# Reworked DMA loading of the context squares that feed the VectorE key transposes

A Trainium2 kernel in raw Bass, reviewed for correctness before it was run.

## The reference

~~~python
import numpy as np
import jax
import jax.numpy as jnp
def _softmax(x, axis=-1):
    return jax.nn.softmax(x, axis=axis)
def _gelu(x):
    return jax.nn.gelu(x, approximate=True)
def _silu(x):
    return jax.nn.silu(x)
def _sigmoid(x):
    return jax.nn.sigmoid(x)
def _layernorm(x, axis=-1, eps=1e-05):
    m = jnp.mean(x, axis=axis, keepdims=True)
    v = jnp.var(x, axis=axis, keepdims=True)
    return (x - m) / jnp.sqrt(v + eps)
def _scatter_add(tgt, idx, src, axis=0):
    return tgt.at[idx].add(src)
def _segment_sum(src, seg, n):
    return jax.ops.segment_sum(src, seg, n)
kernel_name = 'mk_flamingo_gated_d1_seqx_r4_fa5512'
def setup_inputs(seed: int=0):
    np.random.seed(seed)
    _w = jnp.asarray
    def _rec_inputs():
        import jax
        import jax.numpy as jnp
        _rk = jax.random.key(seed)
        x = -0.0003929 + 0.9999 * jax.random.normal(jax.random.fold_in(_rk, 1), (64, 256, 256), jnp.float32)
        _lenS = 256 - jax.random.randint(jax.random.fold_in(_rk, 7), (64,), 0, max(1, 256 // 4) + 1, jnp.int32)
        _lenS2 = 77 - jax.random.randint(jax.random.fold_in(_rk, 8), (64,), 0, max(1, 77 // 4) + 1, jnp.int32)
        _ctx_1024P = jax.random.normal(jax.random.fold_in(_rk, 11), (64, 16, 256), jnp.float32)
        _ctx_1024c = jax.random.dirichlet(jax.random.fold_in(_rk, 511), 0.3 * jnp.ones((16,), jnp.float32), (64, 77))
        _ctx_1024t = jnp.einsum('bsk,bkd->bsd', _ctx_1024c, _ctx_1024P)
        _ctx_1024t = _ctx_1024t * jax.lax.rsqrt(jnp.mean(jnp.square(_ctx_1024t)) + 1e-12) * 0.953939
        ctx_1024 = 2.81802e-05 + 1.00001 * (_ctx_1024t + 0.3 * jax.random.normal(jax.random.fold_in(_rk, 611), (64, 77, 256), jnp.float32))
        _validS = jnp.arange(256)[None, :] < _lenS[:, None]
        _validS2 = jnp.arange(77)[None, :] < _lenS2[:, None]
        _causal = jnp.tril(jnp.ones((256, 256), dtype=bool))
        mask_BxSxS2_ik0 = jnp.where(jnp.broadcast_to(_validS2[:, None, :], (64, 256, 77)), 0, 1).astype(jnp.int32)
        _g = jax.random.normal(jax.random.fold_in(_rk, 9001), (2, 1), jnp.float32)
        _g = jnp.sign(_g) * jnp.maximum(jnp.abs(_g), 1.0) + (_g == 0) * 1.0
        g_xattn = _g[0]
        g_ffn = _g[1]
        return (x, ctx_1024, mask_BxSxS2_ik0, g_xattn, g_ffn)
    x, ctx_1024, mask_BxSxS2_ik0, g_xattn, g_ffn = _rec_inputs()
    def _L0_xattn_setup():
        import jax, jax.numpy as jnp
        import numpy as np
        NEG = -1000000000.0
        key = jax.random.key(seed)
        k1, k2, k3, k4 = jax.random.split(key, 4)
        B, Sq, Sk, D = (8, 512, 512, 256)
        query = jax.random.normal(k1, (B, Sq, D), dtype=jnp.float32)
        memories = jax.random.normal(k2, (B, Sk, D), dtype=jnp.float32)
        mask = jax.random.randint(k3, (B, Sq, Sk), 0, 2).astype(jnp.int32)
        W = jax.random.normal(k4, (D, D), dtype=jnp.float32) * (1.0 / np.sqrt(D))
        b = jnp.zeros((D,), dtype=jnp.float32)
        return {'query': query, 'memories': memories, 'mask': mask, 'W': W, 'b': b}
    _L0_xattn_all = _L0_xattn_setup()
    _L0_xattn_in = {k: v for k, v in _L0_xattn_all.items() if k in ('W', 'b')}
    del _L0_xattn_all
    def _L0_ffn_setup():
        import jax, jax.numpy as jnp
        import numpy as np
        key = jax.random.key(seed)
        kx, kw = jax.random.split(key)
        x = jax.random.normal(kx, (32, 1024, 256), dtype=jnp.float32)
        weight = jax.random.normal(kw, (256, 256), dtype=jnp.float32) * 0.01
        return {'x': x, 'weight': weight}
    _L0_ffn_all = _L0_ffn_setup()
    _L0_ffn_in = {k: v for k, v in _L0_ffn_all.items() if k in ('weight',)}
    del _L0_ffn_all
    return {'x': x, 'ctx_1024': ctx_1024, 'mask_BxSxS2_ik0': mask_BxSxS2_ik0, 'g_xattn': g_xattn, 'g_ffn': g_ffn, 'L0_xattn_W': _L0_xattn_in['W'], 'L0_xattn_b': _L0_xattn_in['b'], 'L0_ffn_weight': _L0_ffn_in['weight']}
def reference(x, ctx_1024, mask_BxSxS2_ik0, g_xattn, g_ffn, L0_xattn_W, L0_xattn_b, L0_ffn_weight):
    import jax
    import jax.numpy as jnp
    def _L0_xattn_ref(query, memories, mask, W, b):
        import jax, jax.numpy as jnp
        import numpy as np
        NEG = -1000000000.0
        q = jnp.einsum('bsd,od->bso', query, W) + b
        add_mask = (1.0 - mask.astype(q.dtype)) * NEG
        attn_logits = jnp.einsum('bqd,bkd->bqk', q, memories) + add_mask
        attn_weights = jax.nn.softmax(attn_logits, axis=-1)
        attn_outputs = jnp.einsum('bqk,bkd->bqd', attn_weights, memories)
        return attn_outputs
    def _L0_ffn_ref(x, weight):
        import jax, jax.numpy as jnp
        import numpy as np
        b_weight = jnp.sign(weight)
        return jnp.einsum('bsi,oi->bso', x, b_weight)
    x = x + jnp.tanh(g_xattn[0]) * _L0_xattn_ref(_layernorm(x, axis=-1), ctx_1024, mask_BxSxS2_ik0, L0_xattn_W, L0_xattn_b)
    x = x + jnp.tanh(g_ffn[0]) * _L0_ffn_ref(_layernorm(x, axis=-1), L0_ffn_weight)
    return x
_drawn_inputs = setup_inputs
def setup_inputs(seed=0):
    import zlib
    import numpy as np
    out = dict(_drawn_inputs(seed))
    spreads = {'L0_xattn_b': (0.0, 0.1)}
    factors = {}
    for name, (base, spread) in spreads.items():
        noise = np.random.default_rng([zlib.crc32(name.encode()), seed]).standard_normal(out[name].shape)
        drawn = base * np.exp(spread * noise) if base else spread * noise
        out[name] = jnp.asarray(drawn.astype(out[name].dtype))
    for name, factor in factors.items():
        out[name] = (out[name] * factor).astype(out[name].dtype)
    return out
~~~

## The kernel before

This version passed the check below.

~~~python
from contextlib import ExitStack
import concourse.bass as bass
from concourse import mybir
F32 = mybir.dt.float32
F32R = mybir.dt.float32r
I32 = mybir.dt.int32
ALU = mybir.AluOpType
ACT = mybir.ActivationFunctionType
AX = mybir.AxisListType
P = 128
B = 32
N = 8
R = 4
AHEAD = 5
EPS = 1e-5
ROOT = 16.0
NEG = -1e9
DMA = 16
def flamingo_block(nc: bass.Bass, x: bass.AP, ctx: bass.AP, mask: bass.AP, g_xattn: bass.AP,
                   g_ffn: bass.AP, w_q: bass.AP, b_q: bass.AP, w_ffn: bass.AP, out: bass.AP):
    NB, S, D = x.shape
    K = ctx.shape[1]
    T = S // P
    C = D // P
    assert ROOT * ROOT == D and T == 2 and C == 2 and K <= P and NB % N == 0 and 2 * C * K <= 512 and T * D <= 512
    x_rows = x.rearrange("b (p j) d -> b p j d", j=T)
    out_rows = out.rearrange("b (p j) d -> b p j d", j=T)
    mask_pairs = mask.rearrange("b (p j) k -> p b j k", j=T)
    ctx_keys = ctx.rearrange("b k d -> k b d")
    G = P // B
    H = -(-2 * K // B)
    ctx_cols = ctx.rearrange("b k (i e) -> i (b k) e", i=G)
    wq_rows = w_q.rearrange("(p c) i -> p c i", c=C)
    with ExitStack() as stack:
        def sb(name, shape, dt=F32):
            return stack.enter_context(nc.sbuf_tensor(name, shape, dt))
        def ps(name, shape):
            return stack.enter_context(nc.psum_tensor(name, shape, F32))
        def sem(name):
            return stack.enter_context(nc.semaphore(name))
        ident = sb("ident", [P, P])
        ident_r = sb("ident_r", [P, P], F32R)
        wq_raw = sb("wq_raw", [P, C, D])
        wq_c = sb("wq_c", [P, C, D])
        wf_raw = sb("wf_raw", [P, C, D])
        wf_neg = sb("wf_neg", [P, C, D])
        wf_sign = sb("wf_sign", [P, C, D])
        wf_c = sb("wf_c", [P, C, D])
        wf_t = sb("wf_t", [P, C, D], F32R)
        row_sum = sb("row_sum", [P, 2 * C])
        row_mean = sb("row_mean", [P, 2 * C])
        bq_col = sb("bq_col", [P, C])
        g_raw = sb("g_raw", [P, 2])
        g_tanh = sb("g_tanh", [P, 2])
        gate_ffn = sb("gate_ffn", [P, T])
        minus_half = sb("minus_half", [P, 2, T])
        eps = sb("eps", [P, 2, T])
        one = sb("one", [P, T])
        first_exp = sb("first_exp", [P, T])
        wq_copy = sb("wq_copy", [P, D])
        x_in = sb("x_in", [P, N, T, D])
        mask_in = sb("mask_in", [P, N, T, K], I32)
        ctx_v = sb("ctx_v", [K, N, D])
        ctx_sq = sb("ctx_sq", [P, 2, H, B, C])
        ctx_t = sb("ctx_t", [P, 2, C, H * B])
        m_sb = sb("m_sb", [P, C, R, K])
        xs = sb("xs", [P, R, T, D])
        xs_r = sb("xs_r", [P, 2, T, D], F32R)
        x_t = sb("x_t", [P, 2, C, S])
        neg_mask = sb("neg_mask", [P, 2, T, K])
        neg_l = sb("neg_l", [P, 2, T, K])
        neg_max = sb("neg_max", [P, R, T])
        prob = sb("prob", [P, 2, T, K])
        prob_sum = sb("prob_sum", [P, R, T])
        recip = sb("recip", [P, R, T])
        p_t = sb("p_t", [K, 2, S])
        x1 = sb("x1", [P, R, T, D])
        x1_hi = sb("x1_hi", [P, 2, C, S], F32R)
        x1_lo = sb("x1_lo", [P, 2, C, S], F32R)
        st = sb("st", [P, R, 2, T, 3])
        ve = sb("ve", [P, R, 2, T])
        rstd = sb("rstd", [P, R, 2, T])
        mr1 = sb("mr1", [P, R, T])
        shift1 = sb("shift1", [P, R, T])
        c2 = sb("c2", [P, R, T])
        ffn_scaled = sb("ffn_scaled", [P, 2, D])
        y = sb("y", [P, R, T, D])
        xt_ps = ps("xt_ps", [P, C, S])
        ctx_ps = ps("ctx_ps", [P, 512])
        l_ps = ps("l_ps", [P, 512])
        pt_ps = ps("pt_ps", [P, 512])
        pv_ps = ps("pv_ps", [P, T, D])
        x1t_ps = ps("x1t_ps", [P, C, S])
        ffn_ps = [ps(f"ffn_ps{j}", [P, 512]) for j in range(T)]
        wq_loaded = sem("wq_loaded")
        bq_loaded = sem("bq_loaded")
        gates_loaded = sem("gates_loaded")
        wf_loaded = sem("wf_loaded")
        ident_ready = sem("ident_ready")
        half_ready = sem("half_ready")
        ident_r_ready = sem("ident_r_ready")
        gate_ready = sem("gate_ready")
        tanh_ready = sem("tanh_ready")
        prep_step = sem("prep_step")
        wq_mean_done = sem("wq_mean_done")
        wq_sum_done = sem("wq_sum_done")
        wq_ready = sem("wq_ready")
        wf_ready = sem("wf_ready")
        wft_psum = sem("wft_psum")
        wft_ready = sem("wft_ready")
        x_loaded = [sem(f"x_loaded{r}") for r in range(N)]
        mask_loaded = [sem(f"mask_loaded{h}") for h in range(N // 2)]
        ctx_loaded = [sem(f"ctx_loaded{h}") for h in range(N // 2)]
        y_stored = [sem(f"y_stored{r}") for r in range(R)]
        stats1_done = sem("stats1_done")
        ve_done = sem("ve_done")
        rstd_done = sem("rstd_done")
        mr1_done = sem("mr1_done")
        shift1_done = sem("shift1_done")
        xs0_done = sem("xs0_done")
        xs1_done = sem("xs1_done")
        xs_moved = [sem(f"xs_moved{i}") for i in range(2)]
        negmask_done = sem("negmask_done")
        xt_psum = sem("xt_psum")
        xt_done = sem("xt_done")
        xt_half_done = sem("xt_half_done")
        l_psum = sem("l_psum")
        logits_done = sem("logits_done")
        exp_done = sem("exp_done")
        pt_psum = sem("pt_psum")
        pt_done = sem("pt_done")
        recip_done = sem("recip_done")
        pv_psum = sem("pv_psum")
        x1_done = sem("x1_done")
        stats2_done = sem("stats2_done")
        c2_done = sem("c2_done")
        x1t_psum = sem("x1t_psum")
        hi_done = sem("hi_done")
        lo_done = sem("lo_done")
        ffn_psum = sem("ffn_psum")
        ffn_scaled_done = sem("ffn_scaled_done")
        y_done = sem("y_done")
        y_last_done = sem("y_last_done")
        sq_loaded = [sem(f"sq_loaded{h}") for h in range(2)]
        keys_psum = sem("keys_psum")
        keys_done = sem("keys_done")
        m_psum = sem("m_psum")
        m_done = sem("m_done")
        def at_least(eng, s, value):
            if not isinstance(value, int) or value > 0:
                eng.wait_ge(s, value)
        def landed(t0, n, ring=N):
            return t0 * (DMA // ring) + DMA * (n // ring + 1)
        def squares(t0, n):
            return not isinstance(t0, int) or 6 <= t0 + n < NB - 2
        def sq_landed(t0, n):
            return t0 * (G * DMA // 4) + G * DMA * (n // 4 - (n % 4 == 0))
        def norm1_at(n):
            return (n - 3) % R
        def norm2_at(n):
            return (n + 2) % R
        def moves(t0, n):
            return not isinstance(t0, int) or MOVE_FIRST <= t0 + n < MOVE_END
        def moved(t0, n):
            return t0 * (DMA // 2) + DMA * ((n - MOVE_FIRST) // 2 + 1)
        def exists(t0, n):
            return not isinstance(t0, int) or 0 <= t0 + n < NB
        FIRST = N
        LAST = NB - N
        END = NB + 3
        MOVE_FIRST = 6
        MOVE_END = NB - 4
        def pipeline(eng, slot, begin=0):
            for t in range(begin, FIRST):
                slot(t - t % N, t % N)
            with eng.Fori(FIRST // N, LAST // N) as group:
                for r in range(N):
                    slot(group * N, r)
            for t in range(LAST, END):
                slot(t - t % N, t % N)
        block = stack.enter_context(nc.Block())
        @block.sync
        def _(sp):
            def load_x(t0, n):
                sp.dma_start(x_in[:, n % N], x_rows[t0 + n]).then_inc(x_loaded[n % N], DMA)
            def load_mask(t0, n):
                i = n % N
                sp.dma_start(mask_in[:, i:i + 2],
                             mask_pairs[:, bass.ds(t0 + n, 2)]).then_inc(mask_loaded[i // 2], DMA)
            def load_ctx(t0, n):
                i = n % N
                sp.dma_start(ctx_v[:, i:i + 2],
                             ctx_keys[:, bass.ds(t0 + n, 2)]).then_inc(ctx_loaded[i // 2], DMA)
            def load_squares(t0, n, groups):
                h = n // 2 % 2
                for i in groups:
                    keys = ctx_cols[i][bass.ds((t0 + n) * K, H * B)].rearrange("(h s) e -> s h e", s=B)
                    sp.dma_start(ctx_sq[i * B:(i + 1) * B, h].rearrange("p h r c -> p h (r c)"),
                                 keys).then_inc(sq_loaded[h], DMA)
            def move_xs(t0, n):
                i = n % 2
                sp.wait_ge(xs0_done, t0 + n + 1)
                sp.wait_ge(xs1_done, t0 + n + 1)
                sp.dma_start(xs_r[:, i].bitcast(F32), xs[:, n % R]).then_inc(xs_moved[i], DMA)
            load_x(0, 0)
            load_ctx(0, 0)
            load_x(0, 1)
            load_x(0, 2)
            load_mask(0, 0)
            load_ctx(0, 2)
            load_x(0, 3)
            sp.dma_start(wf_raw[:], w_ffn.rearrange("(c p) i -> p c i", c=C)).then_inc(wf_loaded, DMA)
            load_x(0, 4)
            load_mask(0, 2)
            def slot(t0, r):
                t = t0 + r
                if moves(t0, r + 2):
                    move_xs(t0, r + 2)
                if exists(t0, r + AHEAD):
                    at_least(sp, x1_done, t - 2)
                    load_x(t0, r + AHEAD)
                if r % 2 == 0 and exists(t0, r + 4):
                    at_least(sp, pv_psum, t - 2)
                    at_least(sp, negmask_done, t - 2)
                    load_ctx(t0, r + 4)
                    load_mask(t0, r + 4)
                if r % 2 == 0 and exists(t0, r + 6) and squares(t0, r + 6):
                    at_least(sp, keys_done, t + 4 if not isinstance(t, int) or t >= 4 else 0)
                    load_squares(t0, r + 6, range(1))
                if r % 2 == 1 and exists(t0, r + 5) and squares(t0, r + 5):
                    load_squares(t0, r + 5, range(1, G))
                if exists(t0, r - 3):
                    i = (r - 3) % R
                    sp.wait_ge(y_done, t - 2)
                    sp.wait_ge(y_last_done, t - 2)
                    sp.dma_start(out_rows[t - 3], y[:, i]).then_inc(y_stored[i], DMA)
            pipeline(sp, slot)
            for i in range(R):
                sp.wait_ge(y_stored[i], DMA * (NB // R))
        @block.gpsimd
        def _(pool):
            pool.memset(ident[:], 0.0).then_inc(ident_ready, 1)
            pool.memset(one[:], 1.0 / ROOT).then_inc(half_ready, 1)
            pool.memset(minus_half[:], -0.5).then_inc(half_ready, 1)
            pool.memset(eps[:], D * EPS).then_inc(half_ready, 1)
            pool.wait_ge(ident_ready, 1)
            pool.affine_select(out=ident[:], in_=ident[:], compare_op=ALU.not_equal, fill=1.0, base=0,
                               pattern=[[-1, P]], channel_multiplier=1).then_inc(ident_ready, 1)
            pool.wait_ge(half_ready, 3)
            def add_eps(i, kinds):
                pool.tensor_tensor(ve[:, i, kinds], st[:, i, kinds, :, 2], eps[:, kinds], ALU.add).then_inc(ve_done, 1)
            def power(i, kinds, k):
                pool.wait_ge(ve_done, k)
                pool.tensor_tensor(rstd[:, i, kinds], ve[:, i, kinds], minus_half[:, kinds],
                                   ALU.pow).then_inc(rstd_done, 1)
            def shift(n):
                i = norm1_at(n)
                pool.tensor_tensor(mr1[:, n % R], st[:, i, 0, :, 1], rstd[:, i, 0], ALU.mult).then_inc(mr1_done, 1)
            def shift_end(n, k):
                pool.wait_ge(mr1_done, k)
                pool.tensor_tensor(shift1[:, n % R], one[:], mr1[:, n % R], ALU.subtract).then_inc(shift1_done, 1)
            def negmask(n):
                pool.tensor_scalar(neg_mask[:, n % 2], mask_in[:, n % N], -1.0, NEG, ALU.add,
                                   ALU.mult).then_inc(negmask_done, 1)
            def norm1(n):
                pool.wait_ge(stats1_done, n + 1)
                add_eps(norm1_at(n), slice(0, 1))
                power(norm1_at(n), slice(0, 1), n + 1)
            def norm1_scaled(n):
                norm1(n)
                pool.wait_ge(rstd_done, n + 1)
                shift(n)
                shift_end(n, n - 1)
            norm1(0)
            norm1(1)
            pool.wait_ge(mask_loaded[0], DMA)
            negmask(0)
            negmask(1)
            norm1_scaled(2)
            norm1_scaled(3)
            pool.wait_ge(mask_loaded[1], DMA)
            pool.wait_ge(logits_done, 1)
            negmask(2)
            norm1_scaled(4)
            def last_sum(t0, n):
                i = n % R
                pool.wait_ge(ffn_scaled_done, t0 + n + 1)
                if exists(t0, n - R):
                    pool.wait_ge(y_stored[i], landed(t0, n - R, R))
                pool.tensor_tensor(y[:, i, T - 1], ffn_scaled[:, n % 2], x1[:, i, T - 1],
                                   ALU.add).then_inc(y_last_done, 1)
            def mask_there(t0, n):
                pool.wait_ge(mask_loaded[n % N // 2], landed(t0, n))
                pool.wait_ge(logits_done, t0 + n - 1)
            def slot(t0, r):
                t = t0 + r
                kinds = slice(0 if exists(t0, r + 3) else 1, 2 if exists(t0, r - 2) else 1)
                late = isinstance(t, int) and t == 2
                if late:
                    mask_there(t0, r + 1)
                    negmask(r + 1)
                    pool.wait_ge(gate_ready, 2)
                if exists(t0, r + 3):
                    pool.wait_ge(stats1_done, t + 4)
                if exists(t0, r - 2):
                    pool.wait_ge(stats2_done, t - 1)
                if kinds.start < kinds.stop:
                    add_eps(r % R, kinds)
                    power(r % R, kinds, t + 4)
                    pool.wait_ge(rstd_done, t + 4)
                if exists(t0, r + 3):
                    shift(r + 3)
                if exists(t0, r - 2):
                    pool.tensor_tensor(c2[:, (r - 2) % R], rstd[:, r % R, 1], gate_ffn[:],
                                       ALU.mult).then_inc(c2_done, 1)
                if exists(t0, r + 3):
                    shift_end(r + 3, t + 2)
                if exists(t0, r + 1) and not late:
                    mask_there(t0, r + 1)
                if exists(t0, r - 3):
                    last_sum(t0, r - 3)
                if exists(t0, r + 1) and not late:
                    negmask(r + 1)
            pipeline(pool, slot, 2)
        @block.scalar
        def _(act):
            def scale_rows(t0, n):
                act.wait_ge(shift1_done, t0 + n - 1)
                act.wait_ge(x_loaded[n % N], landed(t0, n))
                at_least(act, xt_psum, t0 + n - 3)
                for j, done in enumerate((xs0_done, xs1_done)):
                    act.activation(xs[:, n % R, j], x_in[:, n % N, j], ACT.Identity,
                                   scale=rstd[:, norm1_at(n), 0, j:j + 1],
                                   bias=shift1[:, n % R, j:j + 1]).then_inc(done, 1)
            def keys_step(pair, count):
                act.wait_ge(keys_psum, count)
                act.activation(ctx_t[:, pair, :, 0:2 * K], ctx_ps[:, 0:C * 2 * K].rearrange("p (c k) -> p c k", c=C),
                               ACT.Copy).then_inc(keys_done, 2)
            def m_step(c, pair, count, psum=ctx_ps):
                act.wait_ge(m_psum, count)
                act.activation(m_sb[:, c, 2 * pair:2 * pair + 2],
                               psum[:, 0:2 * K].rearrange("p (b k) -> p b k", b=2),
                               ACT.Copy, scale=-ROOT).then_inc(m_done, 1)
            def transposed_half(n):
                act.wait_ge(xt_psum, n + 1)
                act.activation(x_t[:, n, 0], xt_ps[:, 0], ACT.Identity, bias=one[:, 0:1]).then_inc(xt_done, 1)
            act.dma_start(wq_raw[:], wq_rows).then_inc(wq_loaded, DMA)
            act.dma_start(bq_col[:], b_q.rearrange("(p c) -> p c", c=C)).then_inc(bq_loaded, DMA)
            act.wait_ge(half_ready, 3)
            act.activation(first_exp[:], one[:], ACT.Exp)
            act.dma_start(g_raw[:, 0:1], g_xattn.partition_broadcast(P)).then_inc(gates_loaded, DMA)
            act.dma_start(g_raw[:, 1:2], g_ffn.partition_broadcast(P)).then_inc(gates_loaded, DMA)
            act.wait_ge(wq_loaded, DMA)
            act.activation(wq_copy[:], wq_raw[:, 1], ACT.Copy,
                           accum_out=row_sum[:, 1:2]).then_inc(wq_sum_done, 1)
            keys_step(0, 1)
            act.wait_ge(wq_mean_done, C)
            act.activation(wq_c[:, 1], wq_raw[:, 1], ACT.Identity, bias=row_mean[:, 1:2]).then_inc(wq_ready, 1)
            m_step(0, 0, 1)
            m_step(1, 0, 2, pt_ps)
            transposed_half(0)
            def exps(t0, n):
                act.wait_ge(logits_done, t0 + n + 1)
                at_least(act, pt_psum, t0 + n - 1)
                for j in range(T):
                    ins = act.activation(prob[:, n % 2, j], neg_l[:, n % 2, j], ACT.Exp, scale=-1.0,
                                         bias=neg_max[:, n % R, j:j + 1],
                                         accum_out=prob_sum[:, n % R, j:j + 1])
                ins.then_inc(exp_done, 1)
            def transposed_p(t0, n):
                act.wait_ge(pt_psum, t0 + n + 1)
                at_least(act, pv_psum, t0 + n - 1)
                act.activation(p_t[:, n % 2], pt_ps[0:K, 0:S], ACT.Copy,
                               scale=g_tanh[0:K, 0:1]).then_inc(pt_done, 1)
            def transposed_x(t0, n):
                act.wait_ge(xt_psum, t0 + n + 1)
                at_least(act, l_psum, t0 + n - 1)
                act.activation(x_t[:, n % 2], xt_ps[:], ACT.Copy).then_inc(xt_done, 1)
            def scaled_ffn(t0, n):
                act.wait_ge(c2_done, t0 + n + 1)
                act.wait_ge(ffn_psum, t0 + n + 1)
                at_least(act, y_last_done, t0 + n - 1)
                act.activation(ffn_scaled[:, n % 2], ffn_ps[T - 1][:, 0:D], ACT.Copy,
                               scale=c2[:, n % R, T - 1:T]).then_inc(ffn_scaled_done, 1)
            def high(t0, n):
                act.wait_ge(x1t_psum, t0 + n + 1)
                at_least(act, ffn_psum, t0 + n - 1)
                act.activation(x1_hi[:, n % 2], x1t_ps[:], ACT.Copy).then_inc(hi_done, 1)
            transposed_half(1)
            exps(0, 0)
            keys_step(1, 2)
            act.wait_ge(gates_loaded, 2 * DMA)
            act.activation(g_tanh[:], g_raw[:], ACT.Tanh).then_inc(tanh_ready, 1)
            scale_rows(0, 2)
            act.wait_ge(tanh_ready, 1)
            transposed_p(0, 0)
            transposed_x(0, 2)
            exps(0, 1)
            m_step(0, 1, 3)
            m_step(1, 1, 4, ffn_ps[1])
            scale_rows(0, 3)
            def slot(t0, r):
                t = t0 + r
                second = isinstance(t, int) and t == 2
                third = isinstance(t, int) and t == 3
                if exists(t0, r - 1):
                    transposed_p(t0, r - 1)
                if second:
                    high(t0, 0)
                    act.wait_ge(wft_psum, 1)
                    for i in range(C):
                        ins = act.activation(wf_t[:, i], ffn_ps[i][:, 0:D], ACT.Copy)
                    ins.then_inc(wft_ready, 1)
                if r % 2 == 0 and exists(t0, r + 2) and not squares(t0, r + 2):
                    keys_step((r // 2 + 1) % 2, 3 if t < 4 else 4)
                if second:
                    scale_rows(t0, 4)
                if exists(t0, r + 1):
                    transposed_x(t0, r + 1)
                if third:
                    high(t0, 1)
                if exists(t0, r - 3):
                    scaled_ffn(t0, r - 3)
                if exists(t0, r - 2) and not second and not third:
                    high(t0, r - 2)
                if third:
                    scale_rows(t0, 5)
                if exists(t0, r):
                    exps(t0, r)
                if r % 2 == 0 and exists(t0, r + 2):
                    m_step(0, (r // 2 + 1) % 2, t + 3)
                if r % 2 == 1 and exists(t0, r + 1):
                    m_step(1, (r // 2 + 1) % 2, t + 3)
                if exists(t0, r + 3) and not second:
                    scale_rows(t0, r + 3)
            pipeline(act, slot, 2)
        @block.vector
        def _(dve):
            def moments(src, i, k, kind, done):
                dve.bn_stats(st[:, k, kind].rearrange("p j s -> p (j s)"),
                             src[:, i].rearrange("p j d -> p d j")).then_inc(done, 1)
            def stats1(t0, n):
                dve.wait_ge(x_loaded[n % N], landed(t0, n))
                at_least(dve, mr1_done, t0 + n - 5)
                moments(x_in, n % N, norm1_at(n), 0, stats1_done)
            step = [0]
            def prepared(ins):
                step[0] += 1
                ins.then_inc(prep_step, 1)
                return step[0]
            def scale_rows(n):
                i = norm1_at(n)
                dve.wait_ge(rstd_done, n + 1)
                for j, done in enumerate((xs0_done, xs1_done)):
                    dve.tensor_scalar(xs[:, n, j], x_in[:, n, j], st[:, i, 0, j:j + 1, 1],
                                      rstd[:, i, 0, j:j + 1], ALU.subtract, ALU.mult).then_inc(done, 1)
            def transposed_half(n):
                dve.wait_ge(xt_psum, n + 1)
                dve.tensor_scalar(x_t[:, n, 1], ffn_ps[0][:, 0:S], 1.0 / ROOT, None, ALU.add).then_inc(xt_half_done, 1)
            stats1(0, 0)
            dve.wait_ge(ident_ready, 2)
            dve.tensor_copy(ident_r[:], ident[:]).then_inc(ident_r_ready, 1)
            dve.wait_ge(wq_loaded, DMA)
            dve.wait_ge(prep_step, prepared(dve.tensor_reduce(row_sum[:, 0:1], wq_raw[:, 0], AX.X, ALU.add)))
            dve.wait_ge(bq_loaded, DMA)
            dve.wait_ge(wq_sum_done, 1)
            for c in range(C):
                dve.tensor_scalar(row_mean[:, c:c + 1], row_sum[:, c:c + 1], bq_col[:, c:c + 1], -1.0 / D,
                                  ALU.subtract, ALU.mult).then_inc(wq_mean_done, 1)
            dve.wait_ge(wq_mean_done, C)
            dve.tensor_scalar(wq_c[:, 0], wq_raw[:, 0], row_mean[:, 0:1], None, ALU.add).then_inc(wq_ready, 1)
            stats1(0, 1)
            scale_rows(0)
            transposed_half(0)
            scale_rows(1)
            stats1(0, 2)
            def signs():
                dve.wait_ge(wf_loaded, DMA)
                dve.wait_ge(prep_step, prepared(dve.tensor_scalar(wf_neg[:], wf_raw[:], 0.0, None, ALU.is_lt)))
                return prepared(dve.scalar_tensor_tensor(out=wf_sign[:], in0=wf_raw[:], scalar=0.0, in1=wf_neg[:],
                                                         op0=ALU.is_gt, op1=ALU.subtract))
            def sign_sums(k):
                dve.wait_ge(prep_step, k)
                return prepared(dve.tensor_reduce(row_sum[:, C:2 * C], wf_sign[:], AX.X, ALU.add))
            def centred_signs(k):
                dve.wait_ge(prep_step, k)
                dve.wait_ge(prep_step, prepared(dve.tensor_scalar(row_mean[:, C:2 * C], row_sum[:, C:2 * C],
                                                                  1.0 / D, None, ALU.mult)))
                for c in range(C):
                    ins = dve.tensor_scalar(wf_c[:, c], wf_sign[:, c], row_mean[:, C + c:C + c + 1], None,
                                            ALU.subtract)
                ins.then_inc(wf_ready, 1)
                dve.wait_ge(tanh_ready, 1)
                for j in range(T):
                    dve.tensor_scalar(gate_ffn[:, j:j + 1], g_tanh[:, 1:2], ROOT, None, ALU.mult).then_inc(gate_ready, 1)
            def logits_there(t):
                dve.wait_ge(l_psum, t + 1)
                dve.wait_ge(negmask_done, t + 1)
            def prob_recip(t0, n):
                dve.wait_ge(exp_done, t0 + n + 1)
                dve.reciprocal(recip[:, n % R], prob_sum[:, n % R]).then_inc(recip_done, 1)
            def logits(n):
                for j in range(T):
                    ins = dve.tensor_tensor_reduce(out=neg_l[:, n % 2, j], in0=l_ps[:, j * K:(j + 1) * K],
                                                   in1=neg_mask[:, n % 2, j], scale=1.0, scalar=3.0e38,
                                                   op0=ALU.add, op1=ALU.min,
                                                   accum_out=neg_max[:, n % R, j:j + 1])
                ins.then_inc(logits_done, 1)
            def residual1(t0, n):
                i = n % R
                dve.wait_ge(pv_psum, t0 + n + 1)
                dve.wait_ge(recip_done, t0 + n + 1)
                at_least(dve, y_last_done, t0 + n - 3)
                for j in range(T):
                    ins = dve.scalar_tensor_tensor(out=x1[:, i, j], in0=pv_ps[:, j], scalar=recip[:, i, j:j + 1],
                                                   in1=x_in[:, n % N, j], op0=ALU.mult, op1=ALU.add)
                ins.then_inc(x1_done, 1)
            def first_sum(t0, n):
                i = n % R
                dve.wait_ge(ffn_psum, t0 + n + 1)
                dve.wait_ge(c2_done, t0 + n + 1)
                if exists(t0, n - R):
                    dve.wait_ge(y_stored[i], landed(t0, n - R, R))
                dve.scalar_tensor_tensor(out=y[:, i, 0], in0=ffn_ps[0][:, 0:D], scalar=c2[:, i, 0:1], in1=x1[:, i, 0],
                                         op0=ALU.mult, op1=ALU.add).then_inc(y_done, 1)
            def stats2(t0, n):
                dve.wait_ge(x1_done, t0 + n + 1)
                at_least(dve, ve_done, t0 + n + 2)
                moments(x1, n % R, norm2_at(n), 1, stats2_done)
            def low(t0, n):
                dve.wait_ge(hi_done, t0 + n + 1)
                dve.tensor_tensor(x1_lo[:, n % 2], x1t_ps[:], x1_hi[:, n % 2].bitcast(F32),
                                  ALU.subtract).then_inc(lo_done, 1)
            logits_there(0)
            logits(0)
            transposed_half(1)
            stats1(0, 3)
            logits_there(1)
            logits(1)
            signs_step = signs()
            prob_recip(0, 0)
            sums_step = sign_sums(signs_step)
            residual1(0, 0)
            centred_signs(sums_step)
            stats1(0, 4)
            def slot(t0, r):
                t = t0 + r
                late = isinstance(t, int) and t == 2
                if exists(t0, r - 2) and not late:
                    stats2(t0, r - 2)
                if exists(t0, r + 4) and not late:
                    stats1(t0, r + 4)
                if exists(t0, r):
                    logits_there(t)
                if exists(t0, r - 1) and not late:
                    prob_recip(t0, r - 1)
                if exists(t0, r):
                    logits(r)
                if late:
                    stats1(t0, 5)
                if exists(t0, r - 3):
                    first_sum(t0, r - 3)
                if exists(t0, r - 2):
                    low(t0, r - 2)
                if late:
                    stats2(t0, 0)
                    prob_recip(t0, 1)
                if exists(t0, r - 1):
                    residual1(t0, r - 1)
                if late:
                    stats1(t0, 6)
                if r % 2 == 1 and exists(t0, r + 3) and squares(t0, r + 3):
                    h = (r + 3) // 2 % 2
                    dve.wait_ge(sq_loaded[h], sq_landed(t0, r + 3))
                    dve.wait_ge(m_psum, t + 1)
                    dve.transpose(ctx_t[:, h].rearrange("p c (h s) -> p h c s", s=B),
                                  ctx_sq[:, h].rearrange("p h r c -> p h c r")).then_inc(keys_done, 2)
            pipeline(dve, slot, 2)
        @block.tensor
        def _(pe):
            def keys_step(n):
                for c in range(C):
                    for b in range(2):
                        at = (c * 2 + b) * K
                        ins = pe.transpose(ctx_ps[:, at:at + K],
                                           ctx_v[:, n + b].rearrange("k (p c) -> k c p", c=C)[:, c],
                                           ident[0:K, 0:K])
                ins.then_inc(keys_psum, 1)
            def pair_keys(t0, n):
                pe.wait_ge(ctx_loaded[n % N // 2], landed(t0, n))
                pe.wait_ge(m_done, t0 + n)
                keys_step(n % N)
            def m_step(c, pair, keys, count, psum=ctx_ps):
                pe.wait_ge(keys_done, keys)
                if psum is ctx_ps:
                    at_least(pe, m_done, count - 1)
                for o in range(C):
                    ins = pe.matmul(psum[:, 0:2 * K], wq_c[:, o, c * P:(c + 1) * P], ctx_t[:, pair, o, 0:2 * K],
                                    start=(o == 0), stop=(o == C - 1))
                ins.then_inc(m_psum, 1)
            def warm_up(n):
                for _ in range(n):
                    pe.transpose(x1t_ps[:, 0, 0:P], ident[:], ident[:])
            def transpose_halves(n):
                pe.wait_ge(xs0_done, n + 1)
                pe.wait_ge(xs1_done, n + 1)
                for c, half in enumerate((xt_ps[:, 0], ffn_ps[0][:, 0:S])):
                    for j in range(T):
                        ins = pe.transpose(half[:, j * P:(j + 1) * P], xs[:, n, j, c * P:(c + 1) * P], ident[:])
                ins.then_inc(xt_psum, 1)
            def transpose_x(t0, n):
                if moves(t0, n):
                    pe.wait_ge(xs_moved[n % 2], moved(t0, n))
                else:
                    pe.wait_ge(xs0_done, t0 + n + 1)
                    pe.wait_ge(xs1_done, t0 + n + 1)
                at_least(pe, xt_done, t0 + n)
                for c in range(C):
                    for j in range(T):
                        if moves(t0, n):
                            ins = pe.transpose(xt_ps[:, c, j * P:(j + 1) * P].bitcast(F32R),
                                               xs_r[:, n % 2, j, c * P:(c + 1) * P], ident_r[:])
                        else:
                            ins = pe.transpose(xt_ps[:, c, j * P:(j + 1) * P],
                                               xs[:, n % R, j, c * P:(c + 1) * P], ident[:])
                ins.then_inc(xt_psum, 1)
            pe.wait_ge(ident_ready, 2)
            warm_up(16)
            pe.wait_ge(ctx_loaded[0], DMA)
            keys_step(0)
            warm_up(6)
            pe.wait_ge(wq_ready, C)
            m_step(0, 0, 2, 1)
            m_step(1, 0, 2, 2, pt_ps)
            def logits(n):
                for j in range(T):
                    for c in range(C):
                        ins = pe.matmul(l_ps[:, j * K:(j + 1) * K], x_t[:, n, c, j * P:(j + 1) * P],
                                        m_sb[:, c, n], start=(c == 0), stop=(c == C - 1))
                ins.then_inc(l_psum, 1)
            transpose_halves(0)
            warm_up(5)
            pe.wait_ge(ident_r_ready, 1)
            def transpose_p(t0, n):
                pe.wait_ge(exp_done, t0 + n + 1)
                at_least(pe, pt_done, t0 + n)
                for j in range(T):
                    ins = pe.transpose(pt_ps[0:K, j * P:(j + 1) * P], prob[:, n % 2, j], ident[:])
                ins.then_inc(pt_psum, 1)
            def values(t0, n):
                i = n % N
                pe.wait_ge(pt_done, t0 + n + 1)
                pe.wait_ge(ctx_loaded[i // 2], landed(t0, n))
                at_least(pe, x1_done, t0 + n)
                for j in range(T):
                    ins = pe.matmul(pv_ps[:, j], p_t[:, n % 2, j * P:(j + 1) * P], ctx_v[:, i],
                                    start=True, stop=True)
                ins.then_inc(pv_psum, 1)
            pe.wait_ge(xt_done, 1)
            pe.wait_ge(xt_half_done, 1)
            pe.wait_ge(m_done, 2)
            logits(0)
            transpose_halves(1)
            pair_keys(0, 2)
            warm_up(2)
            pe.wait_ge(xt_done, 2)
            pe.wait_ge(xt_half_done, 2)
            pe.wait_ge(logits_done, 1)
            logits(1)
            transpose_p(0, 0)
            warm_up(3)
            transpose_x(0, 2)
            m_step(0, 1, 4, 3)
            values(0, 0)
            m_step(1, 1, 4, 4, ffn_ps[1])
            def slot(t0, r):
                t = t0 + r
                late = isinstance(t, int) and t == 2
                if exists(t0, r + 1) and not late:
                    transpose_x(t0, r + 1)
                if exists(t0, r - 1):
                    transpose_p(t0, r - 1)
                if late:
                    warm_up(2)
                if r % 2 == 0 and exists(t0, r + 2) and not squares(t0, r + 2) and not late:
                    pair_keys(t0, r + 2)
                if exists(t0, r):
                    pe.wait_ge(xt_done, t + 1)
                    if r % 2 == 0:
                        pe.wait_ge(m_done, t + 2)
                    at_least(pe, logits_done, t)
                if exists(t0, r - 2):
                    pe.wait_ge(x1_done, t - 1)
                    at_least(pe, lo_done, t - 2)
                for j in range(T):
                    for c in range(C):
                        last = (j, c) == (T - 1, C - 1)
                        if exists(t0, r):
                            ins = pe.matmul(l_ps[:, j * K:(j + 1) * K],
                                            x_t[:, r % 2, c, j * P:(j + 1) * P], m_sb[:, c, r % R],
                                            start=(c == 0), stop=(c == C - 1))
                            if last:
                                ins.then_inc(l_psum, 1)
                        if exists(t0, r - 2):
                            ins = pe.transpose(x1t_ps[:, c, j * P:(j + 1) * P],
                                               x1[:, (r - 2) % R, j, c * P:(c + 1) * P], ident[:])
                            if last:
                                ins.then_inc(x1t_psum, 1)
                if late:
                    pe.wait_ge(wf_ready, 1)
                    for i in range(C):
                        for o in range(C):
                            ins = pe.transpose(ffn_ps[i][:, o * P:(o + 1) * P], wf_c[:, o, i * P:(i + 1) * P],
                                               ident[:])
                    ins.then_inc(wft_psum, 1)
                    pair_keys(t0, r + 2)
                if exists(t0, r - 1):
                    values(t0, r - 1)
                if late:
                    transpose_x(t0, r + 1)
                if r % 2 == 0 and exists(t0, r + 2):
                    m_step(0, (r // 2 + 1) % 2, t + 4, t + 3)
                if r % 2 == 1 and exists(t0, r + 1):
                    m_step(1, (r // 2 + 1) % 2, t + 3, t + 3)
                if exists(t0, r - 2):
                    pe.wait_ge(hi_done, t - 1)
                    at_least(pe, y_done, t - 2)
                    at_least(pe, ffn_scaled_done, t - 2)
                    if late:
                        pe.wait_ge(wft_ready, 1)
                    for n, part in enumerate((x1_hi, x1_lo)):
                        if n == 1:
                            pe.wait_ge(lo_done, t - 1)
                        for j in range(T):
                            for c in range(C):
                                ins = pe.matmul(ffn_ps[j][:, 0:D], part[:, r % 2, c, j * P:(j + 1) * P],
                                                wf_t[:, c], start=(n == 0 and c == 0),
                                                stop=(n == 1 and c == C - 1))
                    ins.then_inc(ffn_psum, 1)
            pipeline(pe, slot, 2)
_INS = ["x", "ctx_1024", "mask_BxSxS2_ik0", "g_xattn", "g_ffn", "L0_xattn_W", "L0_xattn_b", "L0_ffn_weight"]
def kernel(**inputs):
    import numpy as _np
    import concourse.bacc as _bacc
    from concourse import mybir as _mybir
    from concourse.bass_utils import run_bass_kernel_spmd as _run
    nc = _bacc.Bacc("TRN2", target_bir_lowering=False, num_devices=1)
    arrays, args = {}, []
    for name in _INS:
        a = _np.ascontiguousarray(inputs[name])
        arrays[f"in_{name}_dram"] = a
        args.append(nc.dram_tensor(f"in_{name}_dram", a.shape, _mybir.dt.from_np(a.dtype), kind="ExternalInput").ap())
    out = nc.dram_tensor("out_0_dram", inputs["x"].shape, _mybir.dt.float32, kind="ExternalOutput").ap()
    flamingo_block(nc, *args, out)
    r = _run(nc, [arrays], core_ids=[0])
    return r.results[0]["out_0_dram"]
~~~

## The change

The change loads the context of a pair of batches into `ctx_sq` with one transfer across all 128 partitions, where it used one 32-partition transfer per column group. The source is the `ctx_cols` view with its group axis kept in front, and the destination is the whole half `ctx_sq[:, h]`. Fewer and wider DMAs should cut issue time on the sync queue and reach more SBUF ports. The 32×32 transposes, the logits and the value path stay as they were.

~~~diff
--- before.py
+++ after.py
@@ -192,12 +192,10 @@
                 sp.dma_start(ctx_v[:, i:i + 2],
                              ctx_keys[:, bass.ds(t0 + n, 2)]).then_inc(ctx_loaded[i // 2], DMA)
             def load_squares(t0, n, groups):
                 h = n // 2 % 2
-                for i in groups:
-                    keys = ctx_cols[i][bass.ds((t0 + n) * K, H * B)].rearrange("(h s) e -> s h e", s=B)
-                    sp.dma_start(ctx_sq[i * B:(i + 1) * B, h].rearrange("p h r c -> p h (r c)"),
-                                 keys).then_inc(sq_loaded[h], DMA)
+                sp.dma_start(ctx_sq[:, h].rearrange("p h r c -> p h (r c)"),
+                             ctx_cols[:, bass.ds((t0 + n) * K, H * B)]).then_inc(sq_loaded[h], DMA)
             def move_xs(t0, n):
                 i = n % 2
                 sp.wait_ge(xs0_done, t0 + n + 1)
                 sp.wait_ge(xs1_done, t0 + n + 1)
~~~

## The check

The check is the build for the chip, then a run in the instruction-level simulator with its race detector on. The run must end, and the outputs must be finite and agree with the reference within bounds. The ways it can end:

A. it passes
B. a data race: two accesses to the same memory (SBUF, PSUM or DRAM) that nothing orders, a PSUM bank conflict among them
C. a semaphore race: a wait that different increments can meet, or an increment or clear that is not ordered with a wait and can change what the wait sees
D. deadlock or hang: instructions wait on each other for ever, whether the build finds the cycle, the simulator stops, or the run times out
E. NaN or inf turns up in an output or on the way
F. wrong values: finite, but they differ from the reference by more than the check allows
G. a read of memory that was never written or still holds another tile's data, or an access out of bounds
H. the build refuses the kernel: no space, an operand or instruction that the hardware rules do not allow, or a check of the builder such as low-precision accumulation
I. the chip stops the program with an error

## The review, before the run

Only `load_squares` changed, so the review covers its operands, its destination, its semaphore and its reader.

**Operand shapes (riskiest).**
- K = 77 and B = 32, so H = ceil(154/32) = 5 and H*B = 160. G = 4, and each group has 64 columns.
- The destination `ctx_sq[:, h].rearrange("p h r c -> p h (r c)")` is [128, 5, 64].
- The source `ctx_cols[:, bass.ds((t0 + n) * K, H * B)]` is [4, 160, 64].
- Both hold 40960 elements, but no leading dimension agrees. Every other `dma_start` in the kernel pairs equal shapes. The old code took care to do so: `"(h s) e -> s h e"` gave [32, 5, 64] against [32, 5, 64].
- The intended mapping needs source order (i, s, h, e), with steps 64, 256, 32*256 and 1 in DRAM. The axes i and s do not merge into one step, so four dimensions are needed. That explains why the old code looped over i.
- A builder that compares shapes, or that must reconcile the two patterns in three dimensions, refuses this call. It is reached while the first slots are traced.

**Layout, if the call were accepted.**
- Destination partition i*32+s at block h must hold row h*32+s, columns of group i.
- Pairing elements in flat order puts row s*5+h there instead. For s = 1, h = 0 that is row 5, not row 1.
- The keys in `ctx_t` would then be permuted against `ctx_v`, with padding rows 154..159 mixed in. The values would be wrong.

**Semaphore count, if accepted.**
- `groups` is now ignored, yet both call sites remain: `range(1)` in the even slot and `range(1, G)` in the odd slot. A pair therefore raises `sq_loaded[h]` by 2*16 = 32, where it was 4*16 = 64.
- `sq_landed` still uses `G * DMA`. For the first pair, n = 6, h = 1, it gives 64*(1 − 0) = 64.
- VectorE at t = 3 waits for 64 and sees 32. The next load on h = 1 is n = 10, issued at t = 4 behind `keys_done >= 8`.
- Pairs 0, 2 and 4 give only 6. The missing 2 come from the very transpose that is waiting, so sync and VectorE wait on each other for ever.

**Write against write, if accepted.**
- The calls at t = 0 and t = 1 both write all of `ctx_sq[:, 1]`.
- No wait on `sq_loaded` stands between them, and `at_least(sp, keys_done, 0)` emits nothing.
- The Trainium skill's page on DMA says two transfers on one queue are not ordered, so a race detector could report this before the pipeline stalls.

**Checked and found safe.**
- Bounds: the largest squared pair is n = 60, and 60*77 + 160 = 4780 is within 64*77 = 4928 rows.
- The partition axis of the SBUF side is dim 0 and covers 128 partitions. `ctx_sq[:, h]` is contiguous along each partition.
- The reader `dve.transpose(ctx_t[:, h]...)` waits on both `sq_loaded[h]` and `m_psum`. Its expressions are unchanged.
- Reuse of a half is guarded by `keys_done` before the even-slot load, as before.
- PSUM use, `xs_r` moves, x, mask and ctx loads, stores and normalisation are untouched and passed before.

**Least trust.** The single `sp.dma_start` with [128, 5, 64] against [4, 160, 64] deserves the least trust. It should stop the build. The stale count of 64 and the double write are the later failures if it does not.

Chances: A 1%, B 12%, C 1%, D 20%, E 1%, F 2%, G 1%, H 61%, I 1%.

Forecast: H

## The result

The version failed with a data race.

~~~text
RaceCondition: Single-core race (core 0)
WRITE(ctx_sq) without proper synchronization with prior op WRITE(ctx_sq) that updates sq_loaded1 to 16, but this WRITE only waited on sq_loaded1 >= 0. Both are SDMA packets (numbered per (queue, engine) ring, over the whole run, in the order their producers registered them): prior is packets on HWDGE queue of SP (qSPDynamicHW) engines 0,1,2,3 (#13 on engine 0); current is packets on HWDGE queue of SP (qSPDynamicHW) engines 0,1,2,3 (#15 on engine 0): same ring (engine 0), but no packet from #13 up to (not including) #15 carries DMB or WB, and a bit on the later packet itself orders nothing befo [cut]
Prior Instruction I-65 :  SP DMACopy out=[dt.float32@ctx_sq_set+320:[[640, 128], [64, 5], [1, 64]]] in=[dt.float32@in_ctx_1024_dram_set+118272:[[64, 4], [256, 160], [1, 64]]] queue=qSPDynamicHW mode=Copy oob_is_err=True cce_op=AluOpType.bypass single_packet=False ant_dge_precooked=False  update:S[sq_loaded1]+=16
Current Instruction I-67 :  SP DMACopy out=[dt.float32@ctx_sq_set+320:[[640, 128], [64, 5], [1, 64]]] in=[dt.float32@in_ctx_1024_dram_set+118272:[[64, 4], [256, 160], [1, 64]]] queue=qSPDynamicHW mode=Copy oob_is_err=True cce_op=AluOpType.bypass single_packet=False ant_dge_precooked=False  update:S[sq_loaded1]+=16
~~~

## Why

**The fault.** The old body of `load_squares` used its third argument. `for i in groups:` wrote only `ctx_sq[i * B:(i + 1) * B, h]`, so each group owned 32 partitions. The two call sites shared a pair between them:
- `load_squares(t0, r + 6, range(1))` in an even slot took partitions 0 to 31.
- `load_squares(t0, r + 5, range(1, G))` in the next odd slot took partitions 32 to 127.

The new body never reads `groups`. Its one DMA writes `ctx_sq[:, h]`, all 128 partitions, and both call sites remain. Every pair that `squares` admits is therefore loaded twice, in full, into the same half.

**How the message comes about.** At t = 0, `r + 6` is 6 and `squares` holds, since 6 <= 6 < 62. Half h is 6 // 2 % 2 = 1. At t = 1, `r + 5` is again 6.

The message agrees. Both I-65 and I-67 read from offset 118272 = 6 * 77 * 256. Both write from offset 320 = 5 * 32 * 2, the start of half 1.

Nothing on the sync engine separates the two. At t = 0 the `keys_done` wait has value 0, so `at_least` emits nothing. The odd-slot call has no wait of its own, and the sync engine never waits on `sq_loaded`. Hence "this WRITE only waited on sq_loaded1 >= 0". Being on one ring does not help: the checker finds that no packet from #13 up to #15 "carries DMB or WB".

**What stands behind the race (not run).** The counts no longer match:
- Two DMAs raise `sq_loaded[1]` by 32 for pair 6, where four raised it by 64. `sq_landed` still asks for `G * DMA` = 64.
- In code order, VectorE stops at t = 3 on that wait, just before the `dve.transpose` that adds 2 to `keys_done`.
- The sync engine stops later, at t = 4, on `keys_done` >= 8, just before it loads pair 10 into half 1.
- `keys_done` stands at 6, from pairs 0, 2 and 4. VectorE waits for the sync engine's next increments, and the sync engine waits for VectorE's transpose.

The layout is also doubtful. The source is [[64, 4], [256, 160], [1, 64]] and the destination [[640, 128], [64, 5], [1, 64]]. If elements pair in flat order, partition i*32+s, block h receives row s*5+h. The transpose's output view "p c (h s) -> p h c s" needs row h*32+s.

**Repair.** No repair is shown. The smallest that the evidence supports is to put back the loop over `groups` (not run as a repair). Its text is the earlier kernel, which passed. Each DMA again owns its own 32 partitions, which removes the overlap at its source. The count of 64 and the row order return with it.

Two narrower changes, neither run:
- Dropping the odd-slot call, which keeps the even slot's `keys_done` wait, and using `DMA` for `G * DMA` in both terms of `sq_landed` should by the code remove the race and the stall, but leave the row order in doubt.
- Waiting on `sq_loaded[h]` between the two calls would order the writes, and leave the redundant load and the count of 32 against 64.

The waits on `m_psum` and `keys_done` and the rest of the pipeline have no part in the reported race.

**Not settled.** The message is cut, and the run stopped at the race. It shows neither the stall nor how the simulator pairs the two unequal patterns.

## On a chip

The reported overlap alone should do little harm, since both DMAs copy the same DRAM rows over the same SBUF bytes; the DMA page of the Trainium skill does say that two DMAs on one queue are not ordered in their writes. The same edit would, by the counts in the code, leave VectorE waiting for 64 with only 32 coming, so a chip would be expected to hang. No chip run is shown.

## The review in hindsight

The review found the true cause under "Write against write, if accepted": "The calls at t = 0 and t = 1 both write all of `ctx_sq[:, 1]`", with no wait between them. It gave that 12% and chose H.

The step that went wrong is "A builder that compares shapes, or that must reconcile the two patterns in three dimensions, refuses this call." That rule was assumed. The evidence offered was that every other `dma_start` pairs equal shapes and that the intended mapping needs four dimensions, which shows a habit of the kernel and a doubt about the layout, and not a limit of the builder.

The DMA page hinted the other way before any run. It picks the engine count as the largest number up to 16 that divides the slowest dimension of both patterns, which has a use when those differ. For 128 and 4 that rule gives 4, and the message shows engines 0 to 3.

With no rule for a refusal, the next question was order among the remaining faults. The second write comes at t = 1 and the starved wait at t = 3, and the sync engine passes t = 1 with no wait before it blocks at t = 4, so a run meets the race before the hang. The review's count of 32 against 64 and its stall are sound by the code.

## What to carry to other kernels

When a helper's loop over a parameter is replaced by one bulk operation, check that the parameter is still used and visit every call site. Calls that once wrote disjoint parts may now each write the whole, and a shared queue does not order their writes. Recount the semaphore as well, because fewer DMAs mean fewer increments against an unchanged wait. Do not count on the build to stop a DMA whose two sides differ in shape: here patterns of [128, 5, 64] and [4, 160, 64] got through to the race detector.
